# A change to a kernel

A Trainium2 kernel in raw Bass. Each change is traced through the code before it is run; then its result is given, and at the end why.

## The inputs

From the reference program:

~~~python
kernel_name = 'mk_macaron_d1_jaxref_r8_0481f6'
_drawn_inputs = setup_inputs
def setup_inputs(seed: int=0):
    np.random.seed(seed)
    _w = jnp.asarray
    def _L0_attn_setup():
        import jax, jax.numpy as jnp
        import numpy as np
        key = jax.random.key(seed)
        ks = jax.random.split(key, 6)
        B_, S, D, N = (8, 512, 128, 16)
        return {'x': jax.random.normal(ks[0], (B_, S, D), dtype=jnp.float32), 'A': jax.random.normal(ks[1], (N, N), dtype=jnp.float32), 'B': jax.random.normal(ks[2], (D, N), dtype=jnp.float32), 'C': jax.random.normal(ks[3], (N, D), dtype=jnp.float32), 'W_out': jax.random.normal(ks[4], (D, D), dtype=jnp.float32) * 0.02, 'b_out': jax.random.normal(ks[5], (D,), dtype=jnp.float32) * 0.02}
    _L0_attn_in = _L0_attn_setup()
    def _L0_ffn_setup():
        import jax, jax.numpy as jnp
        import numpy as np
        D_IN, D_HID = (128, 512)
        def _ternary(key, shape):
            return jax.random.randint(key, shape, -1, 2).astype(jnp.float32)
        def _tlin(x, w, s):
            return jnp.einsum('bsi,oi->bso', x, w) * s
        key = jax.random.key(seed)
        ks = jax.random.split(key, 12)
        inv = lambda fan: 1.0 / np.sqrt(fan).astype(np.float32)
        return {'x': jax.random.normal(ks[0], (4, 256, D_IN), dtype=jnp.float32), 'w1_w': _ternary(ks[1], (D_HID, D_IN)), 'w1_s': jax.random.uniform(ks[2], (D_HID,), dtype=jnp.float32) * inv(D_IN), 'w2_w': _ternary(ks[3], (D_HID, D_IN)), 'w2_s': jax.random.uniform(ks[4], (D_HID,), dtype=jnp.float32) * inv(D_IN), 'h1_w': _ternary(ks[5], (D_HID, D_HID)), 'h1_s': jax.random.uniform(ks[6], (D_HID,), dtype=jnp.float32) * inv(D_HID), 'h2_w': _ternary(ks[7], (D_HID, D_HID)), 'h2_s': jax.random.uniform(ks[8], (D_HID,), dtype=jnp.float32) * inv(D_HID), 'w3_w': _ternary(ks[9], (D_IN, D_HID)), 'w3_s': jax.random.uniform(ks[10], (D_IN,), dtype=jnp.float32) * inv(D_HID)}
    _L0_ffn_in = _L0_ffn_setup()
    _d = {'L0_attn_x': _L0_attn_in['x'], 'L0_attn_A': _L0_attn_in['A'], 'L0_attn_B': _L0_attn_in['B'], 'L0_attn_C': _L0_attn_in['C'], 'L0_attn_W_out': _L0_attn_in['W_out'], 'L0_attn_b_out': _L0_attn_in['b_out'], 'L0_ffn_w1_w': _L0_ffn_in['w1_w'], 'L0_ffn_w1_s': _L0_ffn_in['w1_s'], 'L0_ffn_w2_w': _L0_ffn_in['w2_w'], 'L0_ffn_w2_s': _L0_ffn_in['w2_s'], 'L0_ffn_h1_w': _L0_ffn_in['h1_w'], 'L0_ffn_h1_s': _L0_ffn_in['h1_s'], 'L0_ffn_h2_w': _L0_ffn_in['h2_w'], 'L0_ffn_h2_s': _L0_ffn_in['h2_s'], 'L0_ffn_w3_w': _L0_ffn_in['w3_w'], 'L0_ffn_w3_s': _L0_ffn_in['w3_s']}
    _x0 = _d['L0_attn_x']
    _d['L0_attn_x'] = jax.random.normal(jax.random.fold_in(jax.random.key(seed), 1), (8, 512, 128), dtype=_x0.dtype)
    del _x0
    return _d
def setup_inputs(seed=0):
    import zlib
    import numpy as np
    out = dict(_drawn_inputs(seed))
    spreads = {}
    factors = {}
    for name, (base, spread) in spreads.items():
        noise = np.random.default_rng([zlib.crc32(name.encode()), seed]).standard_normal(out[name].shape)
        drawn = base * np.exp(spread * noise) if base else spread * noise
        out[name] = jnp.asarray(drawn.astype(out[name].dtype))
    for name, factor in factors.items():
        out[name] = (out[name] * factor).astype(out[name].dtype)
    return out
~~~

## The kernel

This version passes the check below. Parts that the changes do not touch are left out, as marked.

~~~python
from contextlib import ExitStack
import concourse.bass as bass
from concourse import mybir
F32 = mybir.dt.float32
F32R = mybir.dt.float32r
I32 = mybir.dt.int32
U16 = mybir.dt.uint16
ALU = mybir.AluOpType
ACT = mybir.ActivationFunctionType
P = 128
SEQS = 8
LENGTH = 512
STATES = 16
HALVES = 2
SEQH = SEQS // HALVES
# ... lines 16 to 18 left out
CHUNKS = 8
CSTEPS = STEPS // CHUNKS
SCOLS = SEQH * BLOCKS
HCOLS = CSTEPS * SCOLS
N = HALVES * HCOLS
FIRST = 3
SKIP = 1
FIRST_PASS = CHUNKS - FIRST - SKIP
HID = 512
KT = HID // P
# ... lines 29 to 34 stand in the diff
    if isinstance(value, int) and value <= 0:
        return
    engine.wait_ge(sem, value)
def build(nc, xT, xtok, w1T, w2T, h1T, h2T, w3T, scales, Ablk, Brep, CTrep, WoutT, ident_d, mask_d, outT):
    with ExitStack() as ctx:
        def sb(name, shape, dt=F32):
            return ctx.enter_context(nc.sbuf_tensor(name, shape, dt))
        def bank(name):
            return ctx.enter_context(nc.psum_tensor(name, [P, N], F32))
        def sem(name):
            return ctx.enter_context(nc.semaphore(name))
# ... lines 46 to 69 left out
        x1c = sb("x1c", [P, N])
        outb = sb("outb", [P, N])
        xnt_f = sb("xnt_f", [P, N])
        xnt_m = sb("xnt_m", [P, N])
        xn2 = sb("xn2", [P, N])
        xb_all = sb("xb_all", [P, CHUNKS * HCOLS])
# ... lines 76 to 80 left out
        s3h = sb("s3h", [P, 1])
        ident = sb("ident", [P, P])
        mask = sb("mask", [P, 6])
        ones = sb("ones", [P, 1])
# ... lines 85 to 90 stand in the diff
        cw_mix = sb("cw_mix", [P, HALVES, P], F32R)
        part_hi = sb("part_hi", [P, 2, P], F32R)
        part_lo = sb("part_lo", [P, 2, P])
        part_own = sb("part_own", [P, 3, P])
        xt_all = x2_all
        st_f = sb("st_f", [P, QT, 6])
        st_m = sb("st_m", [P, QT, 6])
        mv_f = sb("mv_f", [P, QT, 2])
        mv_m = sb("mv_m", [P, QT, 2])
        mr = sb("mr", [P, QT, 2])
        mr_flat = w_raw[:, 0:2 * N]
        mr_rep = mr_flat.rearrange("p (n t) -> p n t", t=2)
        mr_row = nc.dram_tensor("mr_row", (P, QT * 2), F32)
        ve_f = sb("ve_f", [P, QT])
        ve_m = sb("ve_m", [P, QT])
        rs_f = sb("rs_f", [P, QT])
        rs_m = sb("rs_m", [P, QT])
        nmean = sb("nmean", [P, QT])
        nbias = sb("nbias", [P, QT])
        spare = sb("spare", [P, 1])
        spare_act = sb("spare_act", [P, 1])
        mhalf = sb("mhalf", [P, QT])
        epsc = sb("epsc", [P, QT])
        h = sb("h", [P, HCOLS], F32R)
# ... lines 115 to 120 left out
        FR = bank("FR")
        MI = bank("MI")
        SC = bank("SC")
        B2 = [F[2], F[0], F[1], F[3]]
        B1 = [(F[4], F[2]), (F[0], F[1]), (F[4], F[2]), (F[1], F[3])]
        B1_START = [(F[4], MI), (SC, FR), (F[1], F[3]), (F[4], MI)]
        B1_NEXT = [(F[4], MI), (SC, FR), (F[4], MI), (SC, F[0])]
# ... lines 128 to 130 left out
        B3_LAST = [SC, FR, F[4], F[0]]
# ... lines 132 to 137 left out
        ld_scan = sem("ld_scan")
# ... lines 139 to 155 left out
        cw_ready = sem("cw_ready")
# ... lines 157 to 160 left out
        rstd = {k: sem(f"rstd_{k}") for k in "fm"}
        normed = {k: sem(f"normed_{k}") for k in "fm"}
        feat = {k: sem(f"feat_{k}") for k in "fm"}
# ... lines 164 to 174 left out
        th_r = sem("th_r")
        u_r = sem("u_r")
# ... lines 177 to 184 left out
        l3_mm = sem("l3_mm")
        y3_hi_r = sem("y3_hi_r")
        y3_lo_dve = sem("y3_lo_dve")
        y3_lo_pool = sem("y3_lo_pool")
# ... lines 189 to 194 stand in the diff
        step_mm = sem("step_mm")
        step_t = sem("step_t")
        step_h = sem("step_h")
        ends_r = sem("ends_r")
# ... lines 199 to 218 left out
        def l1_banks(g, m, late=False):
            if late:
                return B1_LATE[m]
            if isinstance(g, int) and g <= 1:
                return (B1_START if g == 0 else B1_NEXT)[m]
            return B1[m]
# ... lines 225 to 231 stand in the diff
            return t.rearrange("p (s b) -> p s b", s=SEQH)
        def slot(c):
            return (c - FIRST) % CHUNKS if isinstance(c, int) else c - FIRST
        @block.tensor
        def _(pe):
            def split_mm(out, layer, k, m, hi, lo, first, last, gen, high=True):
                pairs = ([(w_hi, hi), (w_hi, lo)] if high else []) + ([(w_lo, hi), (w_lo, lo)] if gen else [])
                for i, (w, y) in enumerate(pairs):
                    mm = nc.tensor.matmul(out, wtile(w, layer, k, m), y, start=first and i == 0,
                                          stop=last and i == len(pairs) - 1)
                return mm
            def middle_tokens(mid, att):
                pe.wait_ge(l4_out, mid + 1)
                wait(pe, x2_r, att)
                for q in range(QT):
                    mm = nc.tensor.transpose(MI[:, q * P:(q + 1) * P], x1c[:, q * P:(q + 1) * P], ident[:, :])
                mm.then_inc(tok["m"], 1)
            def front_tokens(g):
# ... lines 250 to 253 left out
                for q in range(QT):
                    mm = nc.tensor.transpose(FR[:, q * P:(q + 1) * P], lnin[:, q * P:(q + 1) * P], ident[:, :])
                mm.then_inc(tok["f"], 1)
            def to_features(kind, src, bankt, g):
                pe.wait_ge(normed[kind], through_t(kind, g) + 1)
                if kind == "f" and not (isinstance(g, int) and g <= 1):
                    wait(pe, xn_lo_r, g)
                    wait(pe, y1_r, 4 * g - 2)
                    wait(pe, y3_hi_r, 4 * g - 6)
                for q in range(QT):
                    mm = nc.tensor.transpose(bankt[:, q * P:(q + 1) * P], src[:, q * P:(q + 1) * P], ident[:, :])
                mm.then_inc(feat[kind], 1)
            def layer1(g, m, gen, late=False):
                if m == 0:
                    pe.wait_ge(xn_lo_r, g + 1)
                if isinstance(g, int) and g == 0:
                    if m == 3:
                        pe.wait_ge(y1_r, 1)
                elif isinstance(g, int) and g == 1:
# ... lines 273 to 275 left out
                elif late:
                    if m == 0:
                        wait(pe, y3_hi_r, 4 * g)
                    if m == 2:
                        wait(pe, l4_out, g)
# ... lines 281 to 295 left out
            def layer2(g, m, gen, beside=lambda k: None, ks=range(KT)):
                if m == 0 and ks[0] == 0:
                    if isinstance(g, int) and g == 1:
# ... lines 299 to 303 left out
                if m == 2:
                    wait(pe, l4_out, g)
                for k in ks:
# ... lines 307 to 312 left out
                    mm = split_mm(B2[m][:, :], 2, k, m, y1_hi[:, k, :], y1_lo[:, k, :], k == 0, k == KT - 1, gen)
                    if k == KT - 1:
                        mm.then_inc(l2_mm, 1)
                    beside(k)
            def layer3(g, m, gen, beside=lambda k: None):
                if m == 2:
                    pe.wait_ge(u_r, 4 * g + 7)
                for k in range(KT):
# ... lines 321 to 324 left out
                    mm = split_mm(B3[m][:, :], 3, k, m, y2_hi[:, k, :], y2_lo[:, k, :], k == 0, k == KT - 1, gen)
                    if k == KT - 1:
                        mm.then_inc(l3_mm, 1)
                    beside(k)
            def layer4(g, gen):
                if isinstance(g, int) and g == 0:
                    pe.wait_ge(y3_hi_r, 3)
                else:
                    pe.wait_ge(u_r, 4 * g + 8)
                for k in range(KT):
# ... lines 335 to 339 left out
                    mm = split_mm(B4[:, :], 4, k, 0, y3_hi[:, k, :], y3_lo[:, k, :], k == 0, k == KT - 1, gen)
                mm.then_inc(l4_mm, 1)
            def last_layer3(g, ms, ks, gen):
                for m in ms:
                    for k in ks:
                        if m == 0:
                            pe.wait_ge(y2_lo_pool if k % 2 == 0 else y2_lo_dve, 2 * g + k // 2 + 1)
                        mm = split_mm(B3_LAST[m][:, :], 3, k, m, y2_hi[:, k, :], y2_lo[:, k, :], k == 0, k == KT - 1, gen)
                    if ks[-1] == KT - 1:
                        mm.then_inc(l3_mm, 1)
            def last_layer4(g, r, gen):
                def part(half, ks):
                    cut = slice(half * HCOLS, (half + 1) * HCOLS)
                    for k in ks:
                        mm = split_mm(B4_LAST[half][:, cut], 4, k, 0, y3_hi[:, k, cut], y3_lo[:, k, cut], k == 0, k == KT - 1, gen)
                    return mm
# ... lines 356 to 360 left out
                        pe.wait_ge(y3_lo_dve, (KT - 1) * g + k)
                    part(0, [k])
                    part(1, [k])
                pe.wait_ge(y3_lo_half, r + 1)
# ... lines 365 to 378 stand in the diff
                        pe.wait_ge(mixed, 3)
                    pe.wait_ge(sc_set, n + 1 + SKIP)
                wait(pe, step_h, n * CSTEPS + t)
                if t == 0:
                    states = h_first[:, :] if isinstance(c, int) and c == 0 else h[:, span(CSTEPS - 1)]
                else:
                    states = h[:, span(t - 1)]
                nc.tensor.matmul(SC[:, span(t)], a_mix[:, :], states, start=False, stop=True,
                                 skip_group_check=True).then_inc(step_mm, 1)
            def attention(gb, c):
                pe.wait_ge(step_h, (gb + FIRST_PASS + 1) * CSTEPS)
                wait(pe, x2_r, gb)
                for half in range(HALVES):
                    mm = nc.tensor.matmul(MI[:, half * HCOLS:(half + 1) * HCOLS], cw_mix[:, half, :], h[:, :],
                                          start=True, stop=True)
                mm.then_inc(att_mm, 1)
            def early_turn(g, gen, mid, scan):
                def step(t):
# ... lines 397 to 402 stand in the diff
                    layer2(g, 0, gen, ks=[2])
                    layer4(g - 1, gen)
                    layer2(g, 0, gen, ks=[KT - 1])
                else:
                    layer2(g, 0, gen, lambda k: layer4(g - 1, gen) if k == 2 else None)
                step(0)
                layer2(g, 1, gen)
                middle_tokens(mid, 0)
                step(1)
                layer2(g, 2, gen)
                step(2)
                layer2(g, 3, gen, ks=range(2, KT) if isinstance(g, int) and g == 1 else range(KT))
                step(3)
# ... lines 416 to 422 stand in the diff
                layer3(g, 1, gen)
                step(6)
                layer3(g, 2, gen)
                step(7)
# ... lines 427 to 434 stand in the diff
            def first_layer1():
                out = l1_banks(0, 0)
                w = [[wtile(part, layer, 0, 0) for part in (w_hi, w_lo)] for layer in (0, 1)]
                pe.wait_ge(w_hi_ready, 2)
# ... lines 439 to 445 left out
                for b in range(2):
                    nc.tensor.matmul(out[b][:, :], w[b][0], xn_lo[:, :], start=False, stop=False)
                    mm = nc.tensor.matmul(out[b][:, :], w[b][1], xn_lo[:, :], start=False, stop=True)
                mm.then_inc(l1_mm, 1)
# ... lines 450 to 460 left out
            def first_layer3(y, gen, *pairs):
                for k, m in pairs:
                    w = wtile(w_hi, 3, k, m)
                    low = y is y2_lo
                    mm = nc.tensor.matmul(B3_FIRST[m][:, :], w, y[:, k, :], start=k == 0 and not low,
                                          stop=k == KT - 1 and low and not gen)
                    if gen:
                        mm = nc.tensor.matmul(B3_FIRST[m][:, :], wtile(w_lo, 3, k, m), y[:, k, :], start=False,
                                              stop=k == KT - 1 and low)
                return mm
            def first_turn(gen):
# ... lines 472 to 511 left out
                to_features("f", xnt_f, FR, 2)
            def middle_turn(g, gen, c):
                mid = g - 1
# ... lines 515 to 529 left out
                middle_tokens(mid, c)
                layer2(g, 2, gen, lambda k: first_pass(3 + k // 2) if k % 2 else None)
                if c > 0:
                    to_features("f", xnt_f, FR, g + 1)
# ... lines 534 to 537 left out
                to_features("m", xnt_m, MI, mid)
                if c == 0:
                    pe.wait_ge(ends_r, 1)
                layer3(g, 0, gen, lambda k: x_times_b(mid) if k == 1 else step(0) if k == KT - 1 else None)
# ... lines 542 to 548 left out
            def last_turn(g, r, gen):
# ... lines 550 to 554 left out
                if isinstance(r, int):
# ... lines 556 to 559 left out
            def turn(k, g, gen, att, scan, joined=True):
                def step(t):
                    if scan is not None:
                        scan_step(scan[0], scan[1], t)
                def opening(i):
                    if att is not None and i == 1:
# ... lines 566 to 576 left out
                to_features("f", xnt_f, FR, g + 1)
# ... lines 578 to 591 left out
            def round_(r, gen):
                gb = r * CHUNKS
                n = gb + FIRST_PASS
                if isinstance(r, int):
                    middle_turn(CHUNKS, gen, 2)
                else:
# ... lines 598 to 604 left out
                    to_features("f", xnt_f, FR, gb + CHUNKS)
# ... lines 606 to 613 left out
                if isinstance(r, int):
                    pe.wait_ge(h_nes_r, 1)
                    nc.tensor.matmul(MI[0:1, 0:1], h_nes[:, :], ones[:, :], start=True, stop=True).then_inc(agree_mm, 1)
                last_turn(gb + 2 * CHUNKS - 1, r, gen)
            def first_round(gen):
# ... lines 619 to 621 left out
                early_turn(3, gen, 2, (0, FIRST + SKIP))
                with pe.Fori(4, FIRST_PASS + SKIP + 1) as k:
                    early_turn(k, gen, k - 1, (k - 2 - SKIP, k - 2 + FIRST))
# ... lines 625 to 634 left out
            for q in range(QT):
                if q < QT - 1:
                    pe.wait_ge(normed_first, q + 1)
                else:
                    pe.wait_ge(normed["f"], 1)
                bankt = FR if q < QT // 2 else F[1]
                mm = nc.tensor.transpose(bankt[:, q * P:(q + 1) * P], xnt_f[:, q * P:(q + 1) * P], ident[:, :])
                if q == QT // 2 - 1:
                    mm.then_inc(feat_first, 1)
            mm.then_inc(feat["f"], 1)
# ... lines 645 to 652 left out
            pe.wait_ge(u_r, 2)
            nc.tensor.matmul(SC[:, 0:P], ct[:, :], wout[:, :], start=True, stop=True).then_inc(cw_mm, 1)
            pe.wait_ge(y1_r, 2)
            to_features("f", xnt_f, FR, 1)
# ... lines 657 to 660 left out
            pe.wait_ge(cw_ready, 2)
            nc.tensor.matmul(SC[0:1, 0:1], ne_sum[:, :], ones[:, :], start=True, stop=True).then_inc(gen_mm, 1)
# ... lines 663 to 677 left out
        def _(dve):
            def statistics(kind, g, tile, st, mv):
                for q in range(QT):
                    i = nc.vector.bn_stats(st[:, q, :], tile[:, q * P:(q + 1) * P])
                i.then_inc(bns[kind], 1)
                dve.wait_ge(bns[kind], g + 1)
                nc.vector.memset(spare[:, :], 0.0)
                for q in range(QT):
                    i = nc.vector.bn_aggr(mv[:, q, :], st[:, q, :])
                i.then_inc(var[kind], 1)
            def first_stats(g):
                if isinstance(g, int) and g == 1:
# ... lines 690 to 692 left out
                if isinstance(g, int) and g < TURNED:
# ... lines 694 to 700 left out
            def mean_negated(g):
                dve.wait_ge(var["f"], g + 1)
                nc.vector.tensor_scalar(nmean[:, :], mv_f[:, :, 0], -1.0, None, ALU.mult).then_inc(nmean_r, 1)
            def middle_stats(mid):
                dve.wait_ge(tok["m"], mid + 1)
                statistics("m", mid, MI, st_m, mv_m)
            def normalise(kind, g, bankt, mv, rs, out):
                dve.wait_ge(rstd[kind], g + 1)
                wait(dve, feat[kind], through_t(kind, g))
                for q in range(QT):
# ... lines 711 to 716 stand in the diff
            def gate(g, m, late=False):
                dve.wait_ge(th_r, 4 * g + m + 1)
                wait(dve, y1_r, 4 * g + m - 1)
                nc.vector.scalar_tensor_tensor(out=u[:, m % 2, :], in0=th[:, m % 2, :], scalar=1.0,
                                               in1=l1_banks(g, m, late)[0][:, :],
                                               op0=ALU.add, op1=ALU.mult).then_inc(u_r, 1)
            def gated(g, m, late=False):
                dve.wait_ge(u_r, 4 * g + m + 1)
# ... lines 725 to 728 left out
                nc.vector.scalar_tensor_tensor(out=y1[:, m, :], in0=l1_banks(g, m, late)[1][:, :],
                                               scalar=s12h[:, m:m + 1], in1=u[:, m % 2, :],
                                               op0=ALU.mult, op1=ALU.mult).then_inc(y1_r, 1)
# ... lines 732 to 738 left out
            def low1(g):
                dve.wait_ge(y1_hi_r[KT - 1], g + 1)
                nc.vector.tensor_tensor(y1_lo[:, KT - 1, :], y1[:, KT - 1, :], y1_hi[:, KT - 1, :].bitcast(F32),
                                        ALU.subtract).then_inc(y1_lo_last, 1)
            def low(g, k, hi_r, y, y_hi, y_lo, out_sem):
                dve.wait_ge(hi_r, 4 * g + k + 1)
                nc.vector.tensor_tensor(y_lo[:, k, :], y[:, k, :], y_hi[:, k, :].bitcast(F32), ALU.subtract).then_inc(out_sem, 1)
            def layer4(phase, g, c):
                dve.wait_ge(l4_mm, g + 1)
                if phase == 0:
# ... lines 749 to 754 stand in the diff
                    dve.wait_ge(x2_saved, 16 * (gb + 1))
                    wait(dve, out_sem, 16 * gb)
                    res, dst = cols(x2_all, c), outb[:, :]
                nc.vector.scalar_tensor_tensor(out=dst, in0=B4[:, :], scalar=s3h[:, :], in1=res,
                                               op0=ALU.mult, op1=ALU.add).then_inc(l4_out, 1)
            def scan_low(n, t):
                dve.wait_ge(step_t, n * CSTEPS + t + 1)
                nc.vector.tensor_tensor(h[0:64, span(t)], SC[0:64, span(CSTEPS + t)], h[0:64, span(t)].bitcast(F32),
                                        ALU.subtract).then_inc(step_h, 1)
            def attention(gb, c):
# ... lines 765 to 767 left out
                dve.wait_ge(x1_saved, 16 * min(slot(c) + 1, CHUNKS) if isinstance(c, int) else 16 * CHUNKS)
                nc.vector.scalar_tensor_tensor(out=lnin[:, :], in0=MI[:, :], scalar=sc[:, 4 * KT + 1:4 * KT + 2],
# ... lines 770 to 774 left out
            def mix_parts(i):
                if i == 0:
                    dve.wait_ge(parts, 1)
                    dve.wait_ge(cw_ready, 2)
# ... lines 779 to 784 stand in the diff
                                            ALU.mult).then_inc(parts, 1)
            def mix(i):
                dve.wait_ge(parts, 6)
                out = (a_mix[:, :], cw_mix[:, 0, :], cw_mix[:, 1, :])[i]
                nc.vector.scalar_tensor_tensor(out=out, in0=part_lo[:, min(i, 1), :], scalar=mask[:, 2 * i + 1:2 * i + 2],
                                               in1=part_own[:, i, :], op0=ALU.mult, op1=ALU.add).then_inc(mixed, 1)
# ... lines 791 to 803 left out
                gated(g + 1, KT - 1)
                y1_high(g + 1, KT - 1)
                low(g, 3, y3_hi_r, y23, y3_hi, y3_lo, y3_lo_dve)
            def early_turn(g, mid, scan):
                def step(t):
                    if scan is not None and t is not None:
                        scan_low(scan, t)
                    if scan is None and t in (0, 1):
                        mix_parts(t)
                    if scan is None and t == 6:
                        mix(0)
                    if scan is None and t == 7:
                        mix(1)
                        mix(2)
                low1(g)
                xn_low(g + 1, FR if isinstance(g, int) and g + 1 < TURNED else xnt_f)
                layer4(0, g - 1, g - 1)
                step(0)
                first_stats(g + 2)
                middle_stats(mid)
# ... lines 824 to 830 stand in the diff
                if isinstance(g, int) and g == 1:
                    first_gates(g + 1, lambda t: last_low2() if t == 4 else None, (4, None, None, None))
                else:
                    last_low2()
                    first_gates(g + 1, step, (4, None, 5, None))
                step(6)
                low(g, 1, y3_hi_r, y23, y3_hi, y3_lo, y3_lo_dve)
                step(7)
# ... lines 839 to 844 stand in the diff
                    if c == 0:
                        scan_low(FIRST_PASS - 1, t)
                def step(t):
                    if t is not None:
                        scan_low(FIRST_PASS + c, t)
                if c == 0:
# ... lines 851 to 856 left out
                    middle_stats(mid)
# ... lines 858 to 862 left out
                    normalise("m", mid, MI, mv_m, rs_m, xnt_m)
                    first_pass(7)
                    restart(0)
                else:
# ... lines 867 to 870 left out
                    normalise("f", g + 1, FR, mv_f, rs_f, xnt_f)
                    middle_stats(mid)
                    low(g, 1, y2_hi_r, y23, y2_hi, y2_lo, y2_lo_dve)
                    xn_low(g + 1)
                    normalise("m", mid, MI, mv_m, rs_m, xnt_m)
# ... lines 876 to 886 left out
            def turn(k, g, att, scan, joined=True):
                def step(t):
                    if scan is not None and t is not None:
                        scan_low(scan, t)
                if att is not None:
# ... lines 892 to 898 left out
                normalise("f", g + 1, FR, mv_f, rs_f, xnt_f)
# ... lines 900 to 916 left out
            def last_results(g, r):
                low(g, 1, y3_hi_r, y23, y3_hi, y3_lo, y3_lo_dve)
                low(g, 2, y3_hi_r, y23, y3_hi, y3_lo, y3_lo_dve)
                last_low(slice(0, HCOLS), y3_hi_half, r + 1, y3_lo_half)
                last_low(slice(HCOLS, N), y3_hi_r, 4 * g + 4, y3_lo_dve)
# ... lines 922 to 926 left out
                last_layer4(1, l4_out)
            def last_low(part, ready, value, out_sem):
                dve.wait_ge(ready, value)
                nc.vector.tensor_tensor(y3_lo[:, KT - 1, part], y23[:, KT - 1, part], y3_hi[:, KT - 1, part].bitcast(F32),
                                        ALU.subtract).then_inc(out_sem, 1)
            def last_layer4(half, out_sem):
                cut = slice(half * HCOLS, (half + 1) * HCOLS)
                nc.vector.scalar_tensor_tensor(out=outb[:, cut], in0=B4_LAST[half][:, cut], scalar=s3h[:, :],
                                               in1=cols(x2_all, CHUNKS - 1)[:, cut], op0=ALU.mult, op1=ALU.add).then_inc(out_sem, 1)
# ... lines 936 to 946 left out
            for q in range(QT):
# ... lines 948 to 953 left out
            for q in range(QT):
# ... lines 955 to 957 left out
            nc.vector.tensor_scalar(s1h[:, :], sc[:, 0:KT], 0.5, None, ALU.mult).then_inc(set_up, 1)
            nc.vector.tensor_scalar(s3h[:, :], sc[:, 4 * KT:4 * KT + 1], 0.5, None, ALU.mult).then_inc(set_up, 1)
            dve.wait_ge(set_up, 3)
            nc.vector.tensor_tensor(s12h[:, :], s1h[:, :], sc[:, KT:2 * KT], ALU.mult).then_inc(set_up, 1)
            dve.wait_ge(set_up, 4)
            count(0)
            dve.wait_ge(rstd["f"], 1)
            for q in range(QT):
                nc.vector.tensor_scalar(xnt_f[:, q * P:(q + 1) * P], cols(xt_all, 0)[:, q * P:(q + 1) * P], mv_f[:, q, 0:1],
                                        rs_f[:, q:q + 1], ALU.subtract, ALU.mult).then_inc(normed_first if q < QT - 1 else normed["f"], 1)
            count(1)
            dve.wait_ge(xn_hi_r, 1)
            nc.vector.tensor_tensor(xn_lo[:, 0:N // 2], FR[:, 0:N // 2], xn_hi[:, 0:N // 2].bitcast(F32), ALU.subtract)
            nc.vector.tensor_tensor(xn_lo[:, N // 2:N], F[1][:, N // 2:N], xn_hi[:, N // 2:N].bitcast(F32),
                                    ALU.subtract).then_inc(xn_lo_r, 1)
# ... lines 973 to 988 left out
            nc.vector.tensor_scalar(general[:, :], SC[0:1, 0:1], 0.0, None, ALU.is_gt).then_inc(gen_ready, 1)
            first_stats(2)
            normalise("f", 2, cols(xt_all, 2), mv_f, rs_f, xnt_f)
# ... lines 992 to 1002 left out
            nc.vector.tensor_tensor(y1_lo[:, 2, :], y1[:, 2, :], y1_hi[:, 2, :].bitcast(F32), ALU.subtract).then_inc(y1_lo_r, 1)
# ... lines 1004 to 1014 left out
            def round_(r):
                gb = r * CHUNKS
                if isinstance(r, int):
                    middle_turn(CHUNKS, 2)
                else:
# ... lines 1020 to 1025 left out
                    normalise("f", gb + CHUNKS, FR, mv_f, rs_f, xnt_f)
# ... lines 1027 to 1036 left out
                if isinstance(r, int):
# ... lines 1038 to 1045 left out
                if isinstance(r, int):
                    dve.wait_ge(agree_mm, 1)
                    nc.vector.tensor_scalar(again[:, :], MI[0:1, 0:1], 0.0, None, ALU.is_gt).then_inc(again_r, 1)
# ... lines 1049 to 1061 left out
        def _(act):
            def front(g):
                act.wait_ge(feat["f"], turned(g) + 1)
# ... lines 1065 to 1070 left out
            def layer1(g, m, late=False):
                act.wait_ge(l1_mm, 4 * g + m + 1)
                wait(act, u_r, 4 * g + m - 1)
# ... lines 1074 to 1085 left out
            def gelu(g, m, mm, bankt, s, y_hi, y_read, next_mm, hi_r, between):
                act.wait_ge(mm, 4 * g + m + 1)
# ... lines 1088 to 1092 left out
            def gelu2(g, m, between=lambda: None):
                gelu(g, m, l2_mm, B2[m], sc[:, 2 * KT + m:2 * KT + m + 1], y2_hi,
                     (y3_lo_pool, g) if m == 0 else (y3_lo_dve, (KT - 1) * (g - 1) + m), (l3_mm, 4 * g), y2_hi_r, between)
            def gelu3(g, m, between=lambda: None, banks=B3):
# ... lines 1097 to 1110 stand in the diff
                act.wait_ge(step_h, n * CSTEPS)
                nc.scalar.copy(SC[:, 0:HCOLS], cols(xb_all, c, HCOLS)).then_inc(sc_set, 1)
            def normalise(g, between=lambda: None):
                act.wait_ge(nbias_r, 1)
                wait(act, feat["f"], g)
                for q in range(QT):
                    if q == QT // 2:
                        between()
                    i = nc.scalar.activation(xnt_f[:, q * P:(q + 1) * P], cols(xt_all, g)[:, q * P:(q + 1) * P],
                                             ACT.Identity, bias=nbias[:, q:q + 1], scale=rs_f[:, q:q + 1])
                i.then_inc(normed["f"], 1)
            def early_turn(g, mid, scan):
                def step(t):
                    if scan is not None:
                        scan_step(scan, t)
# ... lines 1126 to 1128 left out
                if isinstance(g, int) and g == 1:
# ... lines 1130 to 1132 left out
                    step(2)
                    gelu2(g, 2)
                    step(3)
                    gelu2(g, 3)
# ... lines 1137 to 1143 stand in the diff
                step(6)
                gelu3(g, 1)
                y1_high(g + 1, 2)
                step(7)
# ... lines 1148 to 1154 stand in the diff
                layer1(g + 1, 2)
            def middle_turn(g, c):
                mid = g - 1
                def first_pass(t):
# ... lines 1159 to 1173 left out
                middle_copy(mid)
                keep_xb(mid)
# ... lines 1176 to 1187 left out
            def turn(g, scan):
                def step(t):
                    if scan is not None:
                        scan_step(scan[0], t)
                if scan is not None:
                    inject(scan[0], scan[1])
# ... lines 1194 to 1214 left out
            def last_turn(g, r):
                for m in range(KT):
                    gelu2(g, m)
                if isinstance(r, int):
# ... lines 1219 to 1226 left out
                for part, ready in ((slice(0, HCOLS), y3_hi_half), (slice(HCOLS, N), y3_hi_r)):
# ... lines 1228 to 1242 left out
            act.dma_start(a_raw[:, :], Ablk).then_inc(ld_scan, 16)
            act.dma_start(b_rep[:, :], Brep).then_inc(ld_scan, 16)
            act.dma_start(mask[:, :], mask_d).then_inc(ld_scan, 16)
# ... lines 1246 to 1251 left out
            act.wait_ge(feat["f"], 1)
# ... lines 1253 to 1263 left out
            normalise(1, beside_normalisation)
# ... lines 1265 to 1267 left out
            nc.scalar.copy(cw_rep[:, :], SC[:, 0:P]).then_inc(cw_ready, 1)
            nc.scalar.copy(part_hi[:, 1, :], SC[:, 0:P]).then_inc(cw_ready, 1)
# ... lines 1270 to 1291 left out
            act.wait_ge(ld_scan, 48)
# ... lines 1293 to 1300 left out
            def round_(r):
                gb = r * CHUNKS
                n = gb + FIRST_PASS
                if isinstance(r, int):
# ... lines 1305 to 1324 left out
                    round_(r)
        @block.gpsimd
        def _(pool):
            def inverse_std(kind, g, mv, ve, rs):
# ... lines 1329 to 1335 stand in the diff
                wait(pool, l2_mm, 4 * g)
                pool.tensor_tensor(y1_lo[:, m, :], y1[:, m, :], y1_hi[:, m, :].bitcast(F32),
                                   ALU.subtract).then_inc(y1_lo_r if m < KT - 1 else y1_lo_last, 1)
            def low(g, k, hi_r, per, y, y_hi, y_lo, out_sem, free):
                pool.wait_ge(hi_r, 4 * g + k + 1)
                wait(pool, *free)
                pool.tensor_tensor(y_lo[:, k, :], y[:, k, :], y_hi[:, k, :].bitcast(F32), ALU.subtract).then_inc(out_sem, 1)
# ... lines 1343 to 1345 left out
            def spread_std(g):
# ... lines 1347 to 1349 left out
                pool.tensor_tensor(mr[:, :, 1], ve_f[:, :], mhalf[:, :], ALU.pow).then_inc(rstd["f"], 1)
            def spread_normalise(g):
# ... lines 1352 to 1354 left out
                pool.tensor_tensor(xnt_f[:, :], cols(x_all, g), mr_rep[:, :, 0], ALU.subtract).then_inc(centred, 1)
                pool.wait_ge(centred, g - TURNED + 1)
                pool.tensor_tensor(xnt_f[:, :], xnt_f[:, :], mr_rep[:, :, 1], ALU.mult).then_inc(spread_normed, 1)
            def bias(g):
                pool.wait_ge(rstd["f"], g + 1)
                pool.wait_ge(nmean_r, 1)
                wait(pool, normed["f"], g)
                pool.tensor_tensor(nbias[:, :], nmean[:, :], rs_f[:, :], ALU.mult).then_inc(nbias_r, 1)
            def early_turn(g, mid):
                spread_std(g + 2)
                inverse_std("m", mid, mv_m, ve_m, rs_m)
                rest(g, True)
                spread_normalise(g + 2)
            def middle_turn(g, c):
                if c > 0:
                    inverse_std("f", g + 1, mv_f, ve_f, rs_f)
                inverse_std("m", g - 1, mv_m, ve_m, rs_m)
                rest(g, True)
            def turn(k, g):
                last = isinstance(k, int) and k == CHUNKS - 1
# ... lines 1375 to 1377 left out
            def rest(g, nxt):
                low(g, 0, y2_hi_r, 2, y23, y2_hi, y2_lo, y2_lo_pool, (l3_mm, 4 * g))
                low(g, 2, y2_hi_r, 2, y23, y2_hi, y2_lo, y2_lo_pool, (l3_mm, 4 * g))
                if nxt:
                    layer1(g + 1, range(1))
# ... lines 1383 to 1388 stand in the diff
            pool.wait_ge(ld_w[0], 16)
            pool.wait_ge(ld_w[1], 16)
            pool.wait_ge(w_hi_ready, 2)
            for half in range(2):
                part = [w[:, 0:WOFF[2]].rearrange("p (l n) -> p l n", l=2)[:, :, half * HID // 2:(half + 1) * HID // 2]
                        for w in (w_lo, w_raw, w_hi)]
                pool.tensor_tensor(part[0], part[1], part[2].bitcast(F32), ALU.subtract).then_inc(w_lo1_ready, 1)
# ... lines 1396 to 1400 left out
            with pool.If(is_general != 0):
                pool.wait_ge(w_hi_ready, len(PIECES) - 1)
                pool.wait_ge(w3_hi_ready, 1)
                pool.tensor_tensor(w_lo[:, WOFF[2]:], w_raw[:, WOFF[2]:], w_hi[:, WOFF[2]:].bitcast(F32),
                                   ALU.subtract).then_inc(w_lo_ready, 1)
# ... lines 1406 to 1417 left out
            def round_(r):
                gb = r * CHUNKS
                if isinstance(r, int):
# ... lines 1421 to 1437 left out
        def _(sp):
            for i in range(2):
                sp.dma_start(xt_all[:, i * N // 2:(i + 1) * N // 2], xtok[:, i * N // 2:(i + 1) * N // 2]).then_inc(ld_x0[i], 16)
            for i, (w, lo, hi) in enumerate(((w1T, 0, HID), (w2T, 0, HID), (h1T, 0, HALF), (h1T, HALF, 2 * HALF),
                                             (h2T, 0, HALF), (h2T, HALF, 2 * HALF), (w3T, 0, KT * P))):
                if i == 2:
                    sp.dma_start(cols(xt_all, 1), xtok[:, N:2 * N]).then_inc(ld_x1, 16)
                off, width = PIECES[i]
                sp.dma_start(w_raw[:, off:off + width], w[:, lo:hi]).then_inc(ld_w[i], 16)
            sp.dma_start(xt_all[:, 2 * N:], xtok[:, 2 * N:]).then_inc(ld_x, 16)
            sp.dma_start(x_all[:, :], xT).then_inc(ld_xall, 16)
            def save_x1(k):
                sp.wait_ge(l4_out, k + 1)
                sp.dma_start(cols(x_all, k), x1c[:, :]).then_inc(x1_saved, 16)
            with sp.Fori(0, SPREAD) as k:
                save_x1(k)
                sp.wait_ge(rstd["f"], TURNED + k + 1)
                sp.dma_start(mr_row[:, :], mr[:, :, :].rearrange("p q t -> p (q t)")).then_inc(mr_saved, 16)
                sp.wait_ge(mr_saved, 16 * (k + 1))
# ... lines 1457 to 1462 stand in the diff
                for c in range(2):
                    sp.wait_ge(x2_r, gb + c + 1)
                    sp.dma_start(cols(x2_all, c), lnin[:, :]).then_inc(x2_saved, 16)
                    if isinstance(r, int):
                        save_x1(CHUNKS - 2 + c)
                with sp.Fori(0, CHUNKS - 2) as k:
                    sp.wait_ge(x2_r, gb + k + 3)
                    sp.dma_start(cols(x2_all, k + 2), lnin[:, :]).then_inc(x2_saved, 16)
                    sp.wait_ge(l4_out, gb + k + CHUNKS + 1)
                    sp.dma_start(outT[:, bass.ds(k * N, N)], outb[:, :]).then_inc(out_sem, 16)
                k = CHUNKS - 2
                sp.wait_ge(l4_out, gb + k + CHUNKS + 1)
                sp.dma_start(outT[:, k * N:(k + 1) * N], outb[:, :]).then_inc(out_sem, 16)
                k = CHUNKS - 1
                if isinstance(r, int):
                    sp.wait_ge(again_r, 1)
                    sp.reg_load(need, again[0:1, 0:1])
                sp.wait_ge(l4_out_half, r + 1)
                sp.dma_start(outT[:, k * N:k * N + HCOLS], outb[:, 0:HCOLS]).then_inc(out_half, 16)
                sp.wait_ge(l4_out, gb + k + CHUNKS + 1)
                sp.dma_start(outT[:, k * N + HCOLS:(k + 1) * N], outb[:, HCOLS:N]).then_inc(out_sem, 16)
            need = sp.alloc_register("need_sp")
            round_(0)
            with sp.If_ne(need, 0):
                with sp.Fori(1, ROUNDS) as r:
                    round_(r)
                sp.wait_ge(out_sem, 16 * CHUNKS * ROUNDS)
                sp.wait_ge(out_half, 16 * ROUNDS)
            with sp.If_eq(need, 0):
                sp.wait_ge(out_sem, 16 * CHUNKS)
                sp.wait_ge(out_half, 16)
def kernel(**inputs):
# ... lines 1495 to 1501 left out
    x = np.roll(v["attn_x"].reshape(HALVES, SEQH, BLOCKS, CHUNKS, CSTEPS, P), -FIRST, axis=3).transpose(3, 0, 4, 1, 2, 5)
    ablk = np.zeros((2, HALVES, 2, STATES, 2, HALVES, 2, STATES), np.float32)
    for half in range(HALVES):
        ablk[:, half, :, :, :, half, :, :] = v["attn_A"].T[:, None, None, :]
    own = np.kron(np.eye(2), np.ones((STATES, 1)))
    half_own = [np.kron(np.ones((2, 1)), np.kron(np.eye(HALVES)[:, half:half + 1], own)) for half in range(HALVES)]
    arrays = {
        "xT": np.ascontiguousarray(x.transpose(5, 0, 1, 2, 3, 4)).reshape(P, -1),
        "xtok": np.concatenate([x[:TURNED].reshape(TURNED, QT, P, P).transpose(2, 0, 1, 3).reshape(P, -1),
                                x[TURNED:].reshape(SPREAD, P, QT, P).transpose(1, 0, 2, 3).reshape(P, -1)], axis=1),
# ... lines 1512 to 1520 left out
        "mask": np.concatenate([np.tile(own, (2 * HALVES, 1))] + half_own, axis=1).astype(np.float32),
    }
    nc = _bacc.Bacc("TRN2", target_bir_lowering=False, num_devices=1)
    args = [nc.dram_tensor(f"in_{n}", a.shape, _mybir.dt.from_np(a.dtype), kind="ExternalInput").ap()
            for n, a in arrays.items()]
    out = nc.dram_tensor("out", (P, CHUNKS * N), F32, kind="ExternalOutput").ap()
    build(nc, *args, out)
    r = _run(nc, [{f"in_{n}": a for n, a in arrays.items()}], core_ids=[0])
    o = np.asarray(r.results[0]["out"]).reshape(P, CHUNKS, HALVES, CSTEPS, SEQH, BLOCKS)
    return np.ascontiguousarray(o.transpose(2, 4, 5, 1, 3, 0)).reshape(SEQS, LENGTH, P)
~~~

## The check

Each version is built for the chip and then run in the instruction-level simulator with its race detector on. The run must end, and the outputs must be finite and agree with the reference within bounds. A version can fail by a data race, a semaphore race, a deadlock, NaN or inf, wrong values, a read of memory that it has not written, or a refusal by the build. The simulator fills memory that was never written with NaN and refuses most reads of bytes that still belong to an earlier tile. The race detector takes semaphore waits and drains, with what follows from them, as order. Queue order serves between TensorE's matmuls and transposes, except in the row-tile case below; on another engine it does not order a compute instruction's write after an earlier compute instruction's read, whatever the distance. It also counts as data races, when nothing orders them, two engines on one PSUM bank and 32-partition quadrant, reads included; two matmuls from different row tiles of one tiling mode into one bank and quadrant; and two Pool instructions in which different Q7 cores both read or both write the same 16 partitions, the cores being counted from each operand's start partition. A wait on an engine's compute instruction covers its earlier compute instructions. Most reads of SBUF or PSUM bytes last written under another tensor's name are refused, padding included.

## Change 1, to the kernel above

~~~diff
--- before.py
+++ after.py
@@ -29,6 +29,7 @@
 QT = N // P
 EPS = 1e-5
 WARM = 19
+SCALED = CHUNKS - FIRST
 TURNED = 3
 SPREAD = CHUNKS - TURNED
 def wait(engine, sem, value):
@@ -85,6 +86,10 @@
         a_raw = sb("a_raw", [P, P])
         a_mix = sb("a_mix", [P, P], F32R)
         b_rep = sb("b_rep", [P, 2 * STATES])
+        b_cent = sb("b_cent", [P, 2 * STATES])
+        averages = sb("averages", [P, P])
+        rs_row = nc.dram_tensor("rs_row", (QT, P), F32)
+        rs_rep = sb("rs_rep", [P, HCOLS])
         ct = sb("ct", [P, P])
         wout = sb("wout", [P, P])
         cw_rep = sb("cw_rep", [P, P])
@@ -189,6 +194,12 @@
         l4_mm = sem("l4_mm")
         l4_out = sem("l4_out")
         x1_saved = sem("x1_saved")
+        av_set = sem("av_set")
+        b_mean_mm = sem("b_mean_mm")
+        b_cent_r = sem("b_cent_r")
+        rs_saved = sem("rs_saved")
+        rs_spread = sem("rs_spread")
+        xb_scaled = sem("xb_scaled")
         xn2_r = sem("xn2_r")
         xb_mm = sem("xb_mm")
         sc_set = sem("sc_set")
@@ -225,7 +236,7 @@
         def turned(g):
             return g if isinstance(g, int) and g <= TURNED else g - SPREAD
         def through_t(kind, g):
-            return turned(g) if kind == "f" else g
+            return turned(g) if kind == "f" else g - SCALED
         def span(t):
             return slice(t * SCOLS, (t + 1) * SCOLS)
         def by_seq(t):
@@ -365,14 +376,23 @@
                 part(0, [KT - 1]).then_inc(l4_mm_half, 1)
                 pe.wait_ge(y3_lo_dve, (KT - 1) * (g + 1))
                 part(1, [KT - 1]).then_inc(l4_mm, 1)
-            def x_times_b(c):
-                pe.wait_ge(xn2_r, c + 1)
+            def x_times_b(c, scaled=False):
+                if scaled:
+                    pe.wait_ge(l4_out, c + 1)
+                else:
+                    pe.wait_ge(xn2_r, c - SCALED + 1)
                 wait(pe, step_h, (c - SKIP) * CSTEPS)
+                b, src = (b_cent, x1c) if scaled else (b_rep, xn2)
                 for j in range(2 * HALVES):
                     half = j % HALVES
-                    mm = nc.tensor.matmul(SC[j * 2 * STATES:(j + 1) * 2 * STATES, 0:HCOLS], b_rep[:, :],
-                                          xn2[:, half * HCOLS:(half + 1) * HCOLS], start=True, stop=True)
+                    mm = nc.tensor.matmul(SC[j * 2 * STATES:(j + 1) * 2 * STATES, 0:HCOLS], b[:, :],
+                                          src[:, half * HCOLS:(half + 1) * HCOLS], start=True, stop=True)
                 mm.then_inc(xb_mm, 1)
+            def b_mean():
+                pe.wait_ge(ld_scan, 48)
+                pe.wait_ge(av_set, 1)
+                pe.wait_ge(cw_ready, 2)
+                nc.tensor.matmul(SC[:, 0:2 * STATES], averages[:, :], b_rep[:, :], start=True, stop=True).then_inc(b_mean_mm, 1)
             def scan_step(n, c, t):
                 if t == 0:
                     if isinstance(n, int) and n == 0:
@@ -397,6 +417,7 @@
                     if scan is not None:
                         scan_step(scan[0], scan[1], t)
                 if isinstance(g, int) and g == 1:
+                    b_mean()
                     layer2(g, 0, gen, ks=range(2))
                     pe.wait_ge(y3_hi_r, KT)
                     layer2(g, 3, gen, ks=range(2))
@@ -416,7 +437,6 @@
                 layer1(g + 1, 0, gen)
                 layer1(g + 1, 1, gen)
                 step(4)
-                to_features("m", xnt_m, MI, mid)
                 layer3(g, 0, gen)
                 step(5)
                 layer1(g + 1, 2, gen)
@@ -427,8 +447,8 @@
                 layer1(g + 1, 3, gen)
                 layer3(g, 3, gen)
                 if isinstance(mid, int) and mid == 0:
-                    pe.wait_ge(ld_scan, 48)
-                x_times_b(mid)
+                    pe.wait_ge(b_cent_r, 1)
+                x_times_b(mid, True)
             def zeros(n):
                 for _ in range(n):
                     nc.tensor.matmul(SC[:, :], y3_lo[:, 0, 0:P], y3_lo[:, 0, :], start=True, stop=True)
@@ -711,6 +731,10 @@
                     i = nc.vector.tensor_scalar(out[:, q * P:(q + 1) * P], bankt[:, q * P:(q + 1) * P],
                                                 mv[:, q, 0:1], rs[:, q:q + 1], ALU.subtract, ALU.mult)
                 i.then_inc(normed[kind], 1)
+            def scale_xb(c):
+                dve.wait_ge(xb_mm, c + 1)
+                dve.wait_ge(rs_spread, 64 * (c + 1))
+                nc.vector.tensor_tensor(SC[:, 0:HCOLS], SC[:, 0:HCOLS], rs_rep[:, :], ALU.mult).then_inc(xb_scaled, 1)
             def xn_low(g, src=FR):
                 dve.wait_ge(xn_hi_r, g + 1)
                 nc.vector.tensor_tensor(xn_lo[:, :], src[:, :], xn_hi[:, :].bitcast(F32), ALU.subtract).then_inc(xn_lo_r, 1)
@@ -749,6 +773,7 @@
                     dve.wait_ge(ld_xall, 16)
                     wait(dve, x1_saved, 16 * g)
                     wait(dve, tok["m"], g)
+                    wait(dve, xb_mm, min(g, SCALED) if isinstance(g, int) else g)
                     res, dst = cols(x_all, c), x1c[:, :]
                 else:
                     gb = g - CHUNKS
@@ -779,6 +804,8 @@
                     for i, raw in enumerate((a_raw, cw_rep)):
                         nc.vector.tensor_tensor(part_lo[:, i, :], raw[:, :], part_hi[:, i, :].bitcast(F32), ALU.subtract).then_inc(parts, 1)
                     return
+                dve.wait_ge(b_mean_mm, 1)
+                nc.vector.tensor_tensor(b_cent[:, :], b_rep[:, :], SC[:, 0:2 * STATES], ALU.subtract).then_inc(b_cent_r, 1)
                 dve.wait_ge(ld_scan, 48)
                 for i in range(3):
                     nc.vector.tensor_scalar(part_own[:, i, :], part_hi[:, min(i, 1), :].bitcast(F32), mask[:, 2 * i:2 * i + 1], None,
@@ -824,7 +851,6 @@
                 step(1)
                 low(g, 1, y2_hi_r, y23, y2_hi, y2_lo, y2_lo_dve)
                 step(2)
-                normalise("m", mid, MI, mv_m, rs_m, xnt_m)
                 step(3)
                 def last_low2():
                     low(g, 3, y2_hi_r, y23, y2_hi, y2_lo, y2_lo_dve)
@@ -839,6 +865,7 @@
                 low(g, 2, y3_hi_r, y23, y3_hi, y3_lo, y3_lo_dve)
                 gate(g + 1, KT - 1)
                 end_turn(g)
+                scale_xb(mid)
             def middle_turn(g, c):
                 mid = g - 1
                 def first_pass(t):
@@ -1097,14 +1124,17 @@
                 gelu(g, m, l3_mm, banks[m], sc[:, 3 * KT + m:3 * KT + m + 1], y3_hi,
                      (y2_lo_pool if m % 2 == 0 else y2_lo_dve, 2 * g + m // 2 + 1), (l4_mm, g), y3_hi_r, between)
             def middle_copy(c):
-                act.wait_ge(feat["m"], c + 1)
+                act.wait_ge(feat["m"], c - SCALED + 1)
                 nc.scalar.copy(xn2[:, :], MI[:, :]).then_inc(xn2_r, 1)
             def scan_step(n, t):
                 act.wait_ge(step_mm, n * CSTEPS + t + 1)
                 nc.scalar.activation(h[:, span(t)], SC[:, span(t)], ACT.Tanh)
                 nc.scalar.activation(SC[0:64, span(CSTEPS + t)], SC[0:64, span(t)], ACT.Tanh).then_inc(step_t, 1)
-            def keep_xb(c):
-                act.wait_ge(xb_mm, c + 1)
+            def keep_xb(c, scaled=False):
+                if scaled:
+                    act.wait_ge(xb_scaled, c + 1)
+                else:
+                    act.wait_ge(xb_mm, c + 1)
                 place = (c + FIRST) % CHUNKS if isinstance(c, int) else c + FIRST
                 nc.scalar.copy(cols(xb_all, place, HCOLS), SC[:, 0:HCOLS]).then_inc(sc_set, 1)
             def inject(n, c):
@@ -1137,7 +1167,6 @@
                 layer1(g + 1, 0)
                 layer1(g + 1, 1)
                 step(4)
-                middle_copy(mid)
                 step(5)
                 gelu3(g, 0, lambda: layer1(g + 1, 2))
                 y1_high(g + 1, 1)
@@ -1148,7 +1177,7 @@
                 gelu3(g, 2)
                 layer1(g + 1, 3)
                 gelu3(g, 3)
-                keep_xb(mid)
+                keep_xb(mid, True)
                 front_spread(g + 2)
             def first_and_gate(g, step):
                 step(1)
@@ -1329,7 +1358,10 @@
                 pool.wait_ge(var[kind], g + 1)
                 pool.tensor_tensor(ve[:, :], mv[:, :, 1], epsc[:, :], ALU.add).then_inc(veps[kind], 1)
                 pool.wait_ge(veps[kind], g + 1)
-                wait(pool, normed[kind], through_t(kind, g))
+                if kind == "f" or isinstance(g, int) and g > SCALED:
+                    wait(pool, normed[kind], through_t(kind, g))
+                if kind == "m":
+                    wait(pool, rs_saved, 16 * (min(g, SCALED) if isinstance(g, int) else g))
                 pool.tensor_tensor(rs[:, :], ve[:, :], mhalf[:, :], ALU.pow).then_inc(rstd[kind], 1)
             def low1(g, m):
                 pool.wait_ge(y1_hi_r[m], g + 1)
@@ -1383,6 +1415,7 @@
                 low(g, 0, y3_hi_r, 2, y23, y3_hi, y3_lo, y3_lo_pool, (l4_mm, g))
                 if nxt:
                     layer1(g + 1, range(1, KT - 1))
+            pool.memset(averages[:, :], 1.0 / P).then_inc(av_set, 1)
             pool.wait_ge(set_up, 1)
             inverse_std("f", 0, mv_f, ve_f, rs_f)
             pool.wait_ge(normed["f"], 1)
@@ -1457,6 +1490,15 @@
                 wait(sp, spread_normed, k)
                 sp.dma_start(mr_flat,
                              mr_row.rearrange("p n -> (p n)").partition_broadcast(P)).then_inc(mr_spread, 16)
+                sp.wait_ge(rstd["m"], k + 1)
+                with nc.allow_non_contiguous_dma(reason="a column of four values a partition"):
+                    sp.dma_start(rs_row.rearrange("q p -> p q"), rs_m[:, :]).then_inc(rs_saved, 16)
+                sp.wait_ge(rs_saved, 16 * (k + 1))
+                wait(sp, xb_scaled, k)
+                for j in range(2 * HALVES):
+                    half = rs_row[(j % HALVES) * (QT // HALVES):(j % HALVES + 1) * (QT // HALVES), :]
+                    sp.dma_start(rs_rep[j * 2 * STATES:(j + 1) * 2 * STATES, :],
+                                 half.rearrange("q p -> (q p)").partition_broadcast(2 * STATES)).then_inc(rs_spread, 16)
             save_x1(SPREAD)
             def round_(r):
                 gb = r * CHUNKS
~~~

### Trace

1. Hunks in diff order.
 - `SCALED = CHUNKS - FIRST` = 5.
 - New SBUF tensors `b_cent` [128,32], `averages` [128,128], `rs_rep` [128,HCOLS], and DRAM `rs_row` (QT,P).
 - Six new semaphores.
 - `through_t` for "m" becomes `g - SCALED`.
 - `x_times_b` gains a scaled form: `b_cent` and `x1c`, with waits on `l4_out`.
 - New PE `b_mean()` writes `SC[:, 0:32]`, and is called first in `early_turn` when g is 1.
 - The PE early turn loses `to_features("m")`, waits `b_cent_r`, and calls `x_times_b(mid, True)`.
 - DVE gains `scale_xb`, a wait on `xb_mm` before `x1c` is written, and the `b_cent` subtraction in `mix_parts(1)`. It loses `normalise("m")`.
 - ACT: `middle_copy` is re-counted and dropped from early turns, and `keep_xb` can wait on `xb_scaled`.
 - Pool: `inverse_std` waits are changed and `averages` is set.
 - SP sends `rs_m` through `rs_row` into `rs_rep`.

2. Sizes and algebra. The DMA's reason string says four values a partition, so QT = 4, N = 512, HCOLS = 256; steps 0 to 7 give CSTEPS = 8 and SCOLS = 32. Normalised x times B equals rstd times (B minus its feature mean) times x. `averages` of 1/128 yields the column mean of `b_rep` on every partition. In `rs_rep`, row group j holds rows `(j % 2) * 2` and the next of `rs_row`, 256 values. In SC, row group j holds half j % 2, with column q*128+p. They match.

3. Trips. `FIRST_PASS` = 4, so `Fori(4, FIRST_PASS + SKIP + 1)` covers 4 and 5. Early turns are g = 1..5 and mid = 0..4, which is five scaled chunks; middle turns start at mid 5. `middle_copy(5)` waits for feat["m"] at 1, and `x_times_b(5)` waits for xn2_r at 1. The counts agree with SCALED = 5.

4. Operands. `scale_xb` has one PSUM input (SC), one SBUF input and an fp32 PSUM output. The `b_cent` subtraction has one PSUM input. Both are legal, as the Trainium skill's PSUM page allows VectorE at most one tensor input from PSUM. The `averages` memset precedes `av_set`, which `b_mean` awaits. `ld_scan` at 48 covers `b_rep`.

5. SP loop. Could `rs_row` be overwritten while trip k still broadcasts it? Trip k+1 waits `rstd["m"]` at k+2. Pool reaches that only after DVE's var["m"] for mid k+1, which follows DVE's `scale_xb(k)` and its `rs_spread` wait of 64(k+1). That is ordered. `rs_rep` is rewritten after `wait(sp, xb_scaled, k)`, so the four DMAs sharing `rs_spread` never mix with those of the next trip. `rs_m` is rewritten only after `rs_saved` at 16*mid. At mid 5 the bound is 80 = 16 * 5.

6. Could SP and DVE block each other? In turn g, k = g-1: `save_x1(k)` needs l4_out = g, produced early in turn g. `rstd["f"]` at 3+k+1 comes from Pool's `spread_std(g + 2)`, and then `rstd["m"]` follows. Only `scale_xb` at the end of the turn awaits the result. No cycle appears in the printed lines.

7. `x1c` now feeds PE's `x_times_b` too. DVE's layer-4 write at index g waits `xb_mm` at g, capped at 5. At index 1 this needs `x_times_b(0)`, which ended turn 1. PE's `x_times_b` in turn g waits l4_out. That closes.

8. SC after the product: PE writes, DVE multiplies after `xb_mm`, ACT copies after `xb_scaled`, and later scan use waits on `sc_set`. `x_times_b(0)` waits `b_cent_r`, so DVE's read of the mean precedes that write.

9. The new write to SC in `b_mean`. Who used SC just before? `B1_NEXT = [(F[4], MI), (SC, FR), (F[4], MI), (SC, F[0])]`, and `l1_banks` returns it for g = 1. So `layer1(1, 3)`, issued during turn 0, leaves its gate product in SC. DVE reads it in `gate(1, 3)`: `in1=l1_banks(g, m, late)[0][:, :]`, raising u_r to 8 after `th_r` at 8. Is `b_mean`, the first instruction of turn 1, ordered after that read?

10. Its own waits are `ld_scan` 48, `av_set` 1 and `cw_ready` 2. `cw_ready` comes from two ACT copies of the C·W product out of SC, well before. None of them names u_r, th_r or y1_r.

11. Earlier PE waits also count. The printed end of `first_turn` is `to_features("f", xnt_f, FR, 2)`, which waits normed["f"] at 3, `xn_lo_r` 2, `y1_r` 4*2-2 = 6 and `y3_hi_r` 4*2-6 = 2. y1_r of 6 means `gated(1, 1)` has finished, so u_r is at least 6; it guards FR from the m = 1 pair. `gate(1, 3)` is two gates later. y3_hi_r of 2 covers only `gelu3(0, 1)`. The third `normalise` stands in the DVE text right after the `general` test, before the `y1_lo` work of the opening, so it does not reach `gate(1, 3)` either.

12. Does a later guard exist that shows where the kernel stands? After `b_mean`, PE runs two k of `layer2(1, 0)` into F[2] and only then executes `pe.wait_ge(y3_hi_r, KT)`. Turn 0's last `gelu3` may therefore still be running. In the ACT early turn, `layer1(g + 1, 3)` stands just before `gelu3(g, 3)`; on DVE, `gate(g + 1, KT - 1)` stands just before `end_turn(g)`. If turn 0 has that shape, the reads of SC belong to the stretch PE has not yet waited for. `layer4(0)` waits y3_hi_r at 3 instead of u_r at 4g+8, and it too follows `b_mean`.

13. Formerly the next PE write into SC was `x_times_b(0)`, at the end of turn 1, after `layer2(1, 3)` over all k had consumed `y1_hi` of m = 3 and hence after `gate(1, 3)`. The new place takes that protection away. `b_mean` overwrites columns 0 to 31 on all partitions with start set, while DVE may still read the bank. The PSUM page says engines sharing a bank and quadrant need a semaphore. The body of `first_turn` is partly left out, so a u_r wait of 8 there is not excluded; none is printed.

14. A second doubt: DVE's `step` runs `mix_parts(1)` whenever `scan is None`. PE has no scan before turn 3, so turn 2 might repeat the subtraction on an SC that now holds other data. The calls are left out, so this stays open.

15. Weighing. The algebra, counts, DMA handshake and `x1c` guard hold. The leading fault is the early `b_mean` write to SC against `gate(1, 3)` and the ACT tanh of the same bank, with no ordering wait printed. It would surface as a data race at the start of turn 1, before any wrong value is compared. The repeated `mix_parts` is a weaker second. The forecast is a data race, with some doubt for the unprinted waits of `first_turn`.

Verdict before the run: it fails with a data race (chance of passing: 27 in 100).

### Result

The version failed with a data race.

~~~text
PsumBankConflict: PSUM bank conflict (core 0): Activation READ(SC) and the earlier PE WRITE(SC) both use PSUM bank 7, partitions 0-31, and nothing orders them: the earlier instruction is PE instruction #146 and engine Activation is only synchronized with PE instructions through #141.
Prior Instruction I-264 :  PE Matmult wait:S[cw_ready]>=2 out=[dt.float32@SC_set:[[512, 128], [1, 32]]] in=[dt.float32@b_rep_set:[[32, 128], [1, 32]], dt.float32@averages_set:[[128, 128], [1, 128]]] start_tensor_calc=True stop_tensor_calc=True tile_size=(128, 128) tile_position=(0, 0)  update:S[b_mean_mm]++1
Current Instruction I-10051 : ACT Activation wait:S[u_r]>=6 out=[dt.float32@th_set+512:[[1024, 128], [1, 512]]] in=[dt.float32@SC_set:[[512, 128], [1, 512]], 0, dt.float32@s1h_set+3:[[4, 128], [1, 1]], 0] func=ActivationFunctionType.Tanh  update:S[th_r]++1
~~~

## Trying a fix

Steps 9 to 13 found it. PE #146, the `b_mean` matmul, writes SC while ACT's Tanh waiting `u_r` at 6, layer 1 (1, 3), reads it; ACT knows PE only through #141. `b_mean` needs `u_r` at 8, which covers the Tanh and `gate(1, 3)`. Step 14's likely repeat is confined to turn 1.

~~~diff
--- before.py
+++ after.py
@@ -393,4 +393,5 @@
                 pe.wait_ge(av_set, 1)
                 pe.wait_ge(cw_ready, 2)
+                pe.wait_ge(u_r, 2 * KT)
                 nc.tensor.matmul(SC[:, 0:2 * STATES], averages[:, :], b_rep[:, :], start=True, stop=True).then_inc(b_mean_mm, 1)
             def scan_step(n, c, t):
@@ -805,6 +806,4 @@
                         nc.vector.tensor_tensor(part_lo[:, i, :], raw[:, :], part_hi[:, i, :].bitcast(F32), ALU.subtract).then_inc(parts, 1)
                     return
-                dve.wait_ge(b_mean_mm, 1)
-                nc.vector.tensor_tensor(b_cent[:, :], b_rep[:, :], SC[:, 0:2 * STATES], ALU.subtract).then_inc(b_cent_r, 1)
                 dve.wait_ge(ld_scan, 48)
                 for i in range(3):
@@ -853,4 +852,7 @@
                 step(2)
                 step(3)
+                if isinstance(g, int) and g == 1:
+                    dve.wait_ge(b_mean_mm, 1)
+                    nc.vector.tensor_tensor(b_cent[:, :], b_rep[:, :], SC[:, 0:2 * STATES], ALU.subtract).then_inc(b_cent_r, 1)
                 def last_low2():
                     low(g, 3, y2_hi_r, y23, y2_hi, y2_lo, y2_lo_dve)
~~~

`u_r` at 8 is raised by `gate(1, 3)`, itself after the ACT Tanh, so both SC reads precede `b_mean`. A deadlock is unlikely: before `layer4(0)` turn 1 signals nothing else that this gate could need. The subtraction now runs once, before `x_times_b(0)` may overwrite SC. The main risks are a second fault hidden by the first, in the `rs_row` handshake, the MI reuse or unprinted middle turns; on balance a pass is somewhat more likely. Chance of passing: 66 in 100.

The patched version passed the check.

The run confirms that `pe.wait_ge(u_r, 2 * KT)` removes the reported conflict; the patched version was not run on a chip. It cures the fault, and turn 1's first layer 2 matmuls, which follow `b_mean` in PE's queue, now wait for `gate(1, 3)` too. Calling `b_mean` after those with k = KT - 1 should also do, if layer 2's left-out waits cover the k = 3 operand; no run tested it. Moving the subtraction rests on a guess at left-out calls; no run tested that hunk alone, so its need is not proven.

## Why change 1 failed

The deciding rule comes from the message and the Trainium skill's PSUM page: two engines on one bank and quadrant need a semaphore between them. In the kernel before the change this matmul does not exist; the next printed PE write to SC, `x_times_b(0)`, follows layer 2, whose k = 3 operand comes from that gate. On a chip, if the matmul ran first it would overwrite 32 columns before the tanh reads them, and overlapping accesses raise `PSUM_COLLISION`.

The trace in hindsight. The forecast was right, and by the real cause. Steps 9 to 11 decided it, and they hold. The message names the tanh on ACT, which step 15 included; step 13 stressed the DVE gate, which reads the same bank later.

Steps 11 to 13 rested on left-out lines of `first_turn`. The result settles that no hidden wait there orders the write with the tanh.

Step 14's doubt about a second `mix_parts` was not reached by the failing run, and the patched version does not settle it, since it takes the subtraction out of `mix_parts` and ties it to turn 1.

To carry over. When a new matmul borrows a PSUM bank, look up every bank table for the previous turn's tenant, and check that the matmul is ordered, by its own wait or through other waits, after the last reader on each engine, not merely after an older user of that bank.
